# A change to a kernel

A Trainium2 kernel in Tile for eight cores. Each change is traced through the code before it is run; then its result is given, and at the end why.

## The inputs

From the reference program:

~~~python
kernel_name = 'mk_hybrid_d1_jaxref_r8_488964'
~~~

The reference program's inputs, by name, type and shape, before any split over the cores:

~~~text
L0_attn_a_x: bfloat16 [8, 256, 128]
L0_attn_a_Wq: bfloat16 [128, 128]
L0_attn_a_Wk: bfloat16 [128, 128]
L0_attn_a_Wv: bfloat16 [128, 128]
L0_attn_a_Wo: bfloat16 [128, 128]
L0_attn_a_bo: bfloat16 [128]
L0_attn_b_Wqkv: bfloat16 [384, 128]
L0_attn_b_bqkv: bfloat16 [384]
L0_attn_b_Wo: bfloat16 [128, 128]
L0_attn_b_bo: bfloat16 [128]
L0_ffn_router_w: bfloat16 [16, 128]
L0_ffn_bias: bfloat16 [16]
L0_ffn_gate_w: bfloat16 [16, 128, 128]
L0_ffn_up_w: bfloat16 [16, 128, 128]
L0_ffn_down_w: bfloat16 [16, 128, 128]
L0_ffn_sh_gate_w: bfloat16 [128, 256]
L0_ffn_sh_up_w: bfloat16 [128, 256]
L0_ffn_sh_down_w: bfloat16 [256, 128]
~~~

## The kernel

This version passes the check below.

~~~python
import numpy as np
import concourse.bass as bass
import concourse.tile as tile
from concourse import mybir
F32 = mybir.dt.float32
BF = mybir.dt.bfloat16
HF = mybir.dt.float16
ALU = mybir.AluOpType
ACT = mybir.ActivationFunctionType
AX = mybir.AxisListType
ET = mybir.EngineType
EXPS = "natural_log_exp_and_others"
SILUS = "silu_and_others"
ATT_ORDER = (
    "pkm:2 pqm:3 pk:4 k2v pq:6 q2a pv:6 k0v qua q0a q1p p1_10:7|p1_9:2 kua rr10 vba q3p p1_0:3|p1_2:5 "
    "p1_11:4 rr9 cp0 k3p cp2 rr11 k1p p1_8:6|p1_3:7 cp3 rr8 p1_1:3|p1_15:2 cp1 p1_7:5|p1_4:4 rr15 mt20:7 "
    "cp7 ma20w cp4 la0 p1_14:6|p1_5:3 cp5 rr14 p2_8:2|p1_6:5 ex8 p2_10:7|p2_9:4 lb0 ex9 mt31:3 lc0 cp6 "
    "ma31h lr0 p1_12:6|p2_11:2 p2_15:4 ex10 la1 ex11 mt00:3 p2_14:5 ma00w ex15 lb1 ex14 lc1 p2_2:7|p2_1:2 "
    "lr1 ex2 p1_13:3|p2_3:4 rr12 av10 ex1 mt10:5 p2_0:7 ma10w ex3 rr13 ex0 p2_6:6|p2_7:2|p2_4:5 mt30:4 "
    "ex6 p2_5:3 ma30h ex7 av2 ex4 ex5 p2_12:7|p2_13:6 av7 av9 av0 av6 ex12 av1 av4 av5 av15 ex13 av11 av3 "
    "av8 av12 av14 av13 "
).split()
FIRST = int(next(x for x in ATT_ORDER if x[:3] == "p1_").split(":")[0][3:]) // 4
FOLDS = sorted({x[2:4] for x in ATT_ORDER if x[:2] == "ma"})
NPIECE = 4
RS8 = float(1.0 / np.sqrt(8.0))
LAST_DOWN = 8
MOE_ORDER = (
    "pl:1 h5:2 tanh h1:3 silu5 u3:4 s2 h2:5 prA prB h3:6 silu1 red u1:7 mx0 u8:1 mx1 sc sk0 silu3 h6:2 sk1 "
    "h7:3 e0 e1 wv0 uc1 wv1 u2:6 tt3 silu2 ttp1 u6:7 rec silu6 u5:4 c41 c40 u7:5 tt2 uc5 cbt:2 tt6 uc7 ttp5 "
    "u0:6 silu7 g23v h0:4 h4:5 g22v uc8 h8:7 g26v ttp7 u4:3 silu4 g21v d2 d3 silu8 g25v d6 tt4 uc0 d5 ttp8 d1 "
    "g27v silu0 g24v d7 ttv0 d4 g28v d0 d8 "
).split()
def input_shard_spec():
    return {"L0_attn_a_x": (("core_a", "core_b", "hbm"), None, None)}
def _consts():
    import ml_dtypes
    p = np.arange(128)
    ident = np.eye(128, dtype=np.float32)
    causal = (np.arange(64)[None, :] >= (p % 64)[:, None]).astype(np.float32)
    blk = np.zeros((128, 16, 9), np.float32)
    blk[p, p // 8, :] = 1.0
    sel = (np.arange(16)[None, :] == (p % 32)[:, None]).astype(np.float32)
    hm = (((p // 8) % 4)[:, None] == np.arange(4)[None, :]).astype(np.float32)
    er = ((p % 32)[:, None] == (8 * ((np.arange(4) + 1) % 4))[None, :]).astype(np.float32)
    bfc = np.concatenate([ident, causal, blk.reshape(128, 144), sel], axis=1).astype(ml_dtypes.bfloat16)
    fc = np.concatenate([hm, hm / np.sqrt(8.0), er], axis=1).astype(np.float32)
    return bfc, fc
def kernel(tc, ins, outs):
    nc = tc.nc
    out = outs[0]
    V, S, G, T = nc.vector, nc.scalar, nc.gpsimd, nc.tensor
    bfc_np, fc_np = _consts()
    bfc_d = nc.inline_tensor(bfc_np, name="bfc")
    fc_d = nc.inline_tensor(fc_np, name="fcst")
    with tc.sbuf_pool(name="w", bufs=1) as wp, tc.sbuf_pool(name="act", bufs=1) as ap, tc.sbuf_pool(
        name="roll", bufs=4
    ) as rp, tc.psum_pool(name="ps", bufs=1) as pp:
        every = wp.tile([128, 8, 256], BF, name="every")
        res = pp.tile([128, 512], F32, tag="res", name="res")
        def bank(i, name, dt=F32):
            return pp.tile([128, 512 if dt == F32 else 1024], dt, tag=f"b{i}", name=name)
        dma = nc.sync.dma_start
        x0 = wp.tile([128, 2, 128], BF, name="x0")
        dma(x0[:], ins["L0_attn_a_x"][0].rearrange("(p c) d -> p c d", c=2))
        wa = wp.tile([128, 4, 128], BF, name="wa")
        bfc = wp.tile([128, 352], BF, name="bfc_s")
        dma(bfc[:], bfc_d[:])
        for i, k in ((1, "Wk"), (0, "Wq"), (2, "Wv"), (3, "Wo")):
            dma(wa[:, i, :], ins["L0_attn_a_" + k][:, :])
        ident = bfc[:, 0:128]
        causal = bfc[:, 128:192]
        blk = bfc[:, 192:336]
        sel = bfc[:, 336:352]
        fcst = wp.tile([128, 12], F32, name="fcst_s")
        dma(fcst[:], fc_d[:])
        hm = fcst[:, 0:4]
        hms = fcst[:, 4:8]
        er = fcst[:, 8:12]
        bo = wp.tile([1, 2, 128], BF, name="bo_s")
        dma(bo[:, 0, :], ins["L0_attn_a_bo"][:].unsqueeze(0))
        rw = wp.tile([16, 128], BF, name="rw")
        dma(rw[:], ins["L0_ffn_router_w"][:, :])
        rb = wp.tile([128, 16], BF, name="rb")
        dma(rb[:], ins["L0_ffn_bias"][:].unsqueeze(0).to_broadcast([128, 16]))
        gw = wp.tile([128, 18, 128], BF, name="gw")
        uw = wp.tile([128, 18, 128], BF, name="uw")
        dw = wp.tile([128, 18, 128], BF, name="dw")
        for t, k in ((gw, "sh_gate_w"), (uw, "sh_up_w")):
            dma(t[:, 0:2, :].rearrange("p e f -> p (e f)"), ins["L0_ffn_" + k][:, :])
        dma(dw[:, 0:2, :], ins["L0_ffn_sh_down_w"].rearrange("(e d) f -> d e f", e=2))
        wb = wp.tile([128, 4, 128], BF, name="wb")
        def experts(hf):
            sl = slice(2 + 8 * hf, 10 + 8 * hf)
            for t, k in ((gw, "gate_w"), (uw, "up_w")):
                dma(t[:, sl, :], ins["L0_ffn_" + k][8 * hf : 8 * hf + 8].rearrange("e d f -> d e f"))
            dma(
                dw[:, sl, :].rearrange("p (q k) d -> p q k d", q=2),
                ins["L0_ffn_down_w"][8 * hf : 8 * hf + 8].rearrange("e f d -> (e f) d").rearrange("(q p k) d -> p q k d", q=2, k=4),
            )
        dma(wb[:, 0:3, :], ins["L0_attn_b_Wqkv"].rearrange("(t p) i -> p t i", p=128))
        bqr = wp.tile([1, 384], BF, name="bqr")
        dma(
            bqr[:].rearrange("p (c h d) -> p c h d", c=3, h=16),
            ins["L0_attn_b_bqkv"].rearrange("(h c d) -> c h d", h=16, c=3, d=8).unsqueeze(0),
        )
        dma(wb[:, 3, :], ins["L0_attn_b_Wo"][:, :])
        experts(0)
        experts(1)
        dma(bo[:, 1, :], ins["L0_attn_b_bo"][:].unsqueeze(0))
        with tc.manual_schedule(engines={ET.PE, ET.Activation, ET.DVE, ET.Pool}):
            S.preload_act_table_set(EXPS)
            zer = wp.tile([128, 256], HF, name="zer")
            G.memset(zer[:], 0.0)
            eps = wp.tile([128, 1], F32, name="eps")
            G.memset(eps[:], 1e-5)
            one1 = wp.tile([1, 128], BF, name="one1")
            G.memset(one1[:], 1.0)
            va = wp.tile([128, 2, 16, 9], HF, name="va")
            G.memset(va[:], 1.0)
            identh = wp.tile([128, 128], HF, name="identh")
            vb = wp.tile([128, 2, 16, 9], HF, name="vb")
            Mj = {f: wp.tile([128, 2, 128], HF, name="M" + f) for f in FOLDS}
            rt = {}
            junk = {}
            def warm_bank(i):
                junk[0] = bank(i, "junk")
            def warm(n, w=256):
                for _ in range(n):
                    T.matmul(junk[0][:, 0:w], zer[:, 0:128], zer[:, 0:w], start=True, stop=True, skip_group_check=True)
            def late_memsets():
                G.memset(vb[:], 1.0)
                for f in FOLDS:
                    G.memset(Mj[f][:], 0.0)
                for tag in "bd":
                    rt[tag] = dict(
                        gs=ap.tile([128, 2, 8], F32, name="gs" + tag),
                        sm=ap.tile([128, 2, 17], F32, name="smk" + tag),
                        sc=ap.tile([128, 2, 17], F32, name="sc" + tag),
                    )
                    G.memset(rt[tag]["gs"][:], -1e30)
                    G.memset(rt[tag]["sm"][:], 1e30)
                    G.memset(rt[tag]["sc"][:], 2e-20)
            def layernorm(x, tag, banks, jb, natural=False, mid=None, post=None, fill=(0, 0, 0)):
                st = ap.tile([128, 2, 6], F32, name="st" + tag)
                mv = ap.tile([128, 2, 2], F32, name="mv" + tag)
                rs = ap.tile([128, 2], F32, name="rs" + tag)
                xc = ap.tile([128, 2, 128], HF, name="xc" + tag)
                xn = ap.tile([128, 2, 128], HF, name="xn" + tag)
                xT = ap.tile([128, 256], HF, name="xT" + tag)
                warm_bank(jb)
                for c in range(2):
                    V.bn_stats(st[:, c, :], x[c])
                for c in range(2):
                    V.bn_aggr(mv[:, c, :], st[:, c, :])
                S.activation(rs[:], mv[:, :, 1], ACT.Ln, bias=eps[:])
                S.activation(rs[:], rs[:], ACT.Exp, scale=-0.5)
                if post is not None:
                    post()
                for c in range(2):
                    V.tensor_scalar(xc[:, c, :], x[c], mv[:, c, 0:1], None, op0=ALU.subtract)
                if mid is not None:
                    mid()
                warm(fill[0])
                pt = [bank(banks[c], f"xt{c}", HF) for c in range(2)]
                for c in range(2):
                    V.tensor_scalar(xn[:, c, :], xc[:, c, :], rs[:, c : c + 1], None, op0=ALU.mult)
                    T.transpose(pt[c][:, 0:128], xn[:, c, :], identh[:])
                    warm(fill[1 + c])
                for c in range(2):
                    dst = xT[:].rearrange("p (t c) -> p c t", c=2)[:, c, :] if natural else xT[:, c * 128 : c * 128 + 128]
                    V.tensor_copy(dst, pt[c][:, 0:128])
                return xT
            resc = [res[:, 0:128], res[:, 128:256]]
            waT = wp.tile([128, 512], BF, name="waT")
            warm_bank(7)
            warm(8)
            pw = bank(1, "pw", BF)
            def wa_t(i):
                T.transpose(pw[:, i * 128 : i * 128 + 128], wa[:, i, :], ident)
            def a_mid():
                G.tensor_copy(identh[:], ident)
                wa_t(1)
                wa_t(0)
                S.copy(waT[:, 0:256], pw[:, 0:256])
            xT = layernorm([x0[:, 0, :], x0[:, 1, :]], "a", (2, 3), 7, natural=True, mid=a_mid, fill=(2, 0, 1))
            wa_t(2)
            T.matmul(res[:, 0:256], ident, x0[:].rearrange("p c d -> p (c d)"), start=True, stop=False, skip_group_check=True)
            S.copy(waT[:, 256:384], pw[:, 256:384])
            pk, pq, pvv = bank(4, "pk"), bank(5, "pq"), bank(6, "pv")
            T.matmul(pk[:, 0:256], waT[:, 128:256], xT[:], start=True, stop=True)
            T.matmul(pq[:, 0:256], waT[:, 0:128], xT[:], start=True, stop=True)
            for c in range(2):
                T.matmul(pvv[:, c * 128 : c * 128 + 128], xT[:, c * 128 : c * 128 + 128], waT[:, 256:384], start=True, stop=True)
            wa_t(3)
            T.matmul(
                res[:, 0:256].rearrange("p (c d) -> p c d", c=2),
                one1[:],
                bo[:, 0:1, :].to_broadcast([1, 2, 128]),
                start=False,
                stop=False,
                skip_group_check=True,
            )
            warm(4)
            rk = ap.tile([128, 256], HF, name="rk")
            ek = ap.tile([128, 256], HF, name="ek")
            mq = ap.tile([128, 256], HF, name="mq")
            eq = ap.tile([128, 256], HF, name="eq")
            kT = ap.tile([128, 256], HF, name="kTa")
            qT = ap.tile([128, 256], HF, name="qTa")
            ktok = ap.tile([128, 2, 128], HF, name="ktok")
            km = ap.tile([128, 4, 256], HF, name="km")
            S.activation(rk[:], pk[:, 0:256], ACT.Relu, scale=-1.0)
            V.tensor_scalar(mq[:], pq[:, 0:256], 0.0, None, op0=ALU.min)
            S.activation(ek[:], rk[:], ACT.Exp, scale=-1.0)
            S.activation(eq[:], mq[:], ACT.Exp)
            V.scalar_tensor_tensor(kT[:], pk[:, 0:256], 0.0, ek[:], op0=ALU.max, op1=ALU.add)
            V.scalar_tensor_tensor(qT[:], pq[:, 0:256], 0.0, eq[:], op0=ALU.max, op1=ALU.add)
            S.copy(waT[:, 384:512], pw[:, 384:512])
            S.activation(km[:, 3, :], kT[:], ACT.Identity, scale=hm[:, 3:4])
            for j in range(3):
                V.tensor_scalar(km[:, j, :], kT[:], hm[:, j : j + 1], None, op0=ALU.mult)
            pkt = bank(2, "pkt", HF)
            for c in range(2):
                T.transpose(pkt[:, c * 128 : c * 128 + 128], kT[:, c * 128 : c * 128 + 128], identh[:])
            warm(2)
            S.copy(ktok[:].rearrange("p c d -> p (c d)"), pkt[:, 0:256])
            S.copy(va[:, :, :, 0:8], pvv[:, 0:256].rearrange("p (c h d) -> p c h d", c=2, d=8))
            sbt = (3, 4, 5, 1)
            sbanks = [bank(sbt[b], f"sb{b}") for b in range(4)]
            sm = [ap.tile([128, 8, 64], HF, name=f"sm{b}") for b in range(4)]
            def scores(c):
                for j in (0, 1, 3, 2):
                    for par in range(2):
                        t0 = c * 128 + par * 64
                        for b in (3, 0, 2, 1):
                            T.matmul(
                                sbanks[b][64 * par : 64 * par + 64, (c * 4 + j) * 64 : (c * 4 + j) * 64 + 64],
                                km[32 * b : 32 * b + 32, j, t0 : t0 + 64],
                                qT[32 * b : 32 * b + 32, t0 : t0 + 64],
                                start=True,
                                stop=True,
                            )
            scores(0)
            scores(1)
            pst = bank(6, "pst")
            va2 = va[:].rearrange("p c h e -> p c (h e)")
            T.matmul(pst[:, 0:144], ktok[0:64, 0, :], va2[0:64, 0, :], start=True, stop=True)
            T.matmul(pst[:, 144:288], ktok[:, 0, :], va2[:, 0, :], start=True, stop=True)
            T.matmul(pst[:, 288:432], ktok[:, 0, :], va2[:, 0, :], start=True, stop=False)
            T.matmul(pst[:, 288:432], ktok[0:64, 1, :], va2[0:64, 1, :], start=False, stop=True)
            stt = ap.tile([128, 3, 144], HF, name="stt")
            smr = ap.tile([128, 4, 8, 64], HF, name="smr")
            cm4 = causal.unsqueeze(1).to_broadcast([128, 4, 64])
            def sbv(b, c):
                return sbanks[b][:, c * 256 : c * 256 + 256].rearrange("p (j e) -> p j e", j=4)
            def sbcopy(b, c):
                S.copy(smr[:, b, 4 * c : 4 * c + 4, :], sbv(b, c))
            def mask(eng, b, c, raw):
                src = smr[:, b, 4 * c : 4 * c + 4, :] if raw else sbv(b, c)
                eng.tensor_tensor(sm[b][:, 4 * c : 4 * c + 4, :], src, cm4, op=ALU.mult)
            def rows_of(par):
                return slice(64 * par, 64 * par + 64)
            def inter(c, par):
                T.matmul(
                    pav[c][par][rows_of(par), 0:144],
                    qT[:, c * 128 + par * 64 : c * 128 + par * 64 + 64],
                    stt[:, c * 2 + par - 1, :],
                    start=False,
                    stop=True,
                    skip_group_check=True,
                )
            def av_heads(b, c, first):
                for j in range(4):
                    h = 4 * b + j
                    for par in range(2):
                        T.matmul(
                            pav[c][par][rows_of(par), h * 9 : h * 9 + 9],
                            sm[b][rows_of(par), c * 4 + j, :],
                            va[rows_of(par), c, h, :],
                            start=(first and j == 0),
                            stop=True,
                            skip_group_check=True,
                        )
            for c in range(2):
                sbcopy(3, c)
                sbcopy(2, c)
                sbcopy(1, c)
            mask(V, 0, 0, False)
            mask(G, 3, 0, True)
            mask(V, 0, 1, False)
            mask(V, 2, 0, True)
            mask(V, 1, 0, True)
            V.tensor_tensor(
                stt[:],
                pst[:, 0:432].rearrange("p (c e) -> p c e", c=3),
                blk.unsqueeze(1).to_broadcast([128, 3, 144]),
                op=ALU.mult,
            )
            mask(G, 3, 1, True)
            mask(V, 2, 1, True)
            mask(V, 1, 1, True)
            den = ap.tile([128, 2, 16], F32, name="den")
            oa = ap.tile([128, 2, 16, 8], HF, name="oa")
            oT = ap.tile([128, 256], HF, name="oTa")
            pav = []
            pvs = []
            ot = {}
            def den_ops(c):
                for par in range(2):
                    r = rows_of(par)
                    V.tensor_scalar(den[r, c, :], pvs[c][par][r, :, 8], 1e-5, None, op0=ALU.add)
            def oa_ops(c):
                for par in range(2):
                    r = rows_of(par)
                    V.tensor_tensor(
                        oa[r, c], pvs[c][par][r, :, 0:8], den[r, c, :].unsqueeze(2).to_broadcast([64, 16, 8]), op=ALU.mult
                    )
                ot[c] = bank((2, 7)[c], f"ot{c}", HF)
                T.transpose(ot[c][:, 0:128], oa[:, c].rearrange("p h d -> p (h d)"), identh[:])
            for c in range(2):
                pav.append([bank((2, 3)[c], f"pav{c}0"), bank((7, 5)[c], f"pav{c}1")])
                pvs.append([pav[c][par][:, 0:144].rearrange("p (h e) -> p h e", h=16) for par in range(2)])
            for b, c in ((0, 0), (2, 0), (3, 0), (1, 0), (0, 1)):
                av_heads(b, c, b == 0)
            inter(0, 1)
            av_heads(2, 1, False)
            av_heads(3, 1, False)
            inter(1, 0)
            inter(1, 1)
            av_heads(1, 1, False)
            warm_bank(6)
            warm(1)
            den_ops(0)
            V.reciprocal(den[:, 0, :], den[:, 0, :])
            oa_ops(0)
            den_ops(1)
            V.reciprocal(den[:, 1, :], den[:, 1, :])
            V.tensor_copy(oT[:, 0:128], ot[0][:, 0:128])
            wbT = wp.tile([128, 512], BF, name="wbT")
            rwT = wp.tile([128, 16], BF, name="rwT")
            pwb = bank(4, "wtb", BF)
            for i in range(4):
                T.transpose(pwb[:, i * 128 : i * 128 + 128], wb[:, i, :], ident)
            T.transpose(pwb[:, 512:528], rw[:], ident[0:16, 0:16])
            warm(3)
            oa_ops(1)
            V.tensor_copy(oT[:, 128:256], ot[1][:, 0:128])
            S.copy(
                wbT[:, 0:384].rearrange("p (c h d) -> p c h d", c=3, d=8),
                pwb[:, 0:384].rearrange("p (h c d) -> p c h d", c=3, d=8),
            )
            S.copy(wbT[:, 384:512], pwb[:, 384:512])
            S.copy(rwT[:], pwb[:, 512:528])
            late_memsets()
            rb2 = wp.tile([128, 2, 16], F32, name="rb2")
            for c in range(2):
                G.tensor_scalar(rb2[:, c, :], rb[:], 2.0, 3.0, op0=ALU.mult, op1=ALU.add)
            warm(2)
            oTc = oT[:].rearrange("p (t c) -> p c t", c=2)
            for c in range(2):
                T.matmul(resc[c], oTc[:, c, :], waT[:, 384:512], start=False, stop=True, skip_group_check=True)
            wbm = wp.tile([128, 2, 128], BF, name="wbm")
            G.memset(wbm[:], 0.0)
            bqm = wp.tile([1, 2, 128], BF, name="bqm")
            G.memset(bqm[:], 0.0)
            for t, d in ((wbm, wbT[:, 0:256]), (bqm, bqr[:, 0:256])):
                dv = t[:].rearrange("p c (b j e) -> p c b j e", b=4, j=4)[:, :, :, FIRST, :]
                sv = d.rearrange("p (c b j e) -> p c b j e", c=2, b=4, j=4)[:, :, :, FIRST, :]
                G.tensor_copy(dv, sv)
            G.memset(bqm[:].rearrange("p c (b j e) -> p c b j e", b=4, j=4)[:, 1, :, (FIRST + 1) % 4, 0:1], 1.0)
            zc = wp.tile([128, 1], F32, name="zc")
            G.memset(zc[:], 0.0)
            zcol = zc[:]
            def moe(tag, mid, fill):
                R = rt[tag]
                xT = layernorm(resc, "m" + tag, (6, 7), 5, mid=mid, post=lambda: S.preload_act_table_set(SILUS), fill=fill)
                ph, pu, aa, gg, gc, us = {}, {}, {}, {}, {}, {}
                def w_of(w, i, k):
                    if i == 0:
                        return w[:, k, :]
                    lo = 2 + 4 * ((i - 1) // 2)
                    kk = 2 * ((i - 1) % 2) + k
                    return w[:, lo : lo + 4, :].rearrange("p e f -> p (e f)")[:, kk::4]
                def h_mm(i, bk):
                    ph[i] = bank(bk[0], "ph")
                    for k in range(2):
                        T.matmul(ph[i][:, k * 256 : k * 256 + 256], w_of(gw, i, k), xT[:], start=True, stop=True)
                def u_mm(i, bk):
                    pu[i] = bank(bk[0], "pu")
                    for k in range(2):
                        T.matmul(pu[i][:, k * 256 : k * 256 + 256], w_of(uw, i, k), xT[:], start=True, stop=True)
                def silu(i):
                    aa[i] = rp.tile([128, 512], HF, name="a_silu", bufs=9)
                    S.activation(aa[i][:], ph[i][:], ACT.Silu)
                def u_copy(i):
                    us[i] = rp.tile([128, 512], HF, name="u_act", bufs=8)
                    S.copy(us[i][:], pu[i][:])
                def tt(i, eng):
                    gg[i] = rp.tile([128, 512], HF, name="g_act", bufs=9)
                    eng.tensor_tensor(gg[i][:], aa[i][:], (us[i] if i in us else pu[i])[:], op=ALU.mult)
                pcb, cb = {}, {}
                def cb_t(bk):
                    t = bank(bk[0], "pcb", HF)
                    for q in range(4):
                        pcb[q] = t[:, q * 256 : q * 256 + 256]
                        for c in range(2):
                            for j in range(4):
                                T.transpose(
                                    pcb[q][32 * j : 32 * j + 32, c * 128 : c * 128 + 128],
                                    cw[:, c, 4 * q + j : 4 * q + j + 1].to_broadcast([128, 32]),
                                    identh[:],
                                )
                def cb_copy(q):
                    cb[q] = rp.tile([128, 256], HF, name="cb", bufs=4)
                    S.copy(cb[q][:], pcb[q])
                def g2(i, eng):
                    gc[i] = rp.tile([128, 512], HF, name="g2", bufs=8)
                    q = (i - 1) // 2
                    src = cb[q][:] if eng is G else pcb[q]
                    eng.tensor_tensor(
                        gc[i][:].rearrange("p (k t) -> p k t", k=2),
                        gg[i][:].rearrange("p (k t) -> p k t", k=2),
                        src.unsqueeze(1).to_broadcast([128, 2, 256]),
                        op=ALU.mult,
                    )
                def down(i):
                    g = gg[i] if i == 0 else gc[i]
                    for k in range(2):
                        for c in range(2):
                            T.matmul(
                                resc[c],
                                g[:, k * 256 + c * 128 : k * 256 + c * 128 + 128],
                                dw[:, 2 * i + k, :],
                                start=False,
                                stop=(i == LAST_DOWN and k == 1),
                                skip_group_check=True,
                            )
                gs, smk, sc = R["gs"], R["sm"], R["sc"]
                th = ap.tile([128, 2, 16], F32, name="th" + tag)
                s2 = ap.tile([128, 8, 2, 4], F32, name="s2" + tag)
                prs = ap.tile([128, 8, 6], F32, name="prs" + tag)
                m8 = ap.tile([128, 2, 8], F32, name="m8" + tag)
                e8 = ap.tile([128, 2, 8], F32, name="e8" + tag)
                wv = ap.tile([128, 2, 17], F32, name="wv" + tag)
                ws = ap.tile([128, 2], F32, name="ws" + tag)
                cw = ap.tile([128, 2, 16], HF, name="cw" + tag)
                def routing(step):
                    if step == "s2":
                        V.tensor_tensor(
                            s2[:],
                            th[:].rearrange("p c (g a) -> p (c g) a", a=4).unsqueeze(2).to_broadcast([128, 8, 2, 4]),
                            rb2[:].rearrange("p c (g a) -> p (c g) a", a=4).unsqueeze(2).to_broadcast([128, 8, 2, 4]),
                            op=ALU.add,
                        )
                    elif step in ("prA", "prB"):
                        s2f = s2[:].rearrange("p g r a -> p g (r a)")
                        lo, w, sh = (0, 4, 1) if step == "prA" else (4, 2, 2)
                        V.tensor_tensor(prs[:, :, lo : lo + w], s2f[:, :, 0:w], s2f[:, :, sh : sh + w], op=ALU.add)
                    elif step == "red":
                        V.tensor_reduce(gs[:, :, 0:4], prs[:].rearrange("p (c g) s -> p c g s", c=2), axis=AX.X, op=ALU.max)
                    elif step == "rec":
                        V.reciprocal(ws[:], ws[:])
                    else:
                        c = int(step[-1])
                        step = step[:-1]
                        if step == "mx":
                            V.max(m8[:, c, :], gs[:, c, :])
                        elif step == "sk":
                            V.scalar_tensor_tensor(
                                smk[:, c, 0:16].rearrange("p (g a) -> p g a", a=4),
                                gs[:, c, 0:4].unsqueeze(2).to_broadcast([128, 4, 4]),
                                m8[:, c, 1:2],
                                s2[:, 4 * c : 4 * c + 4, 0, :],
                                op0=ALU.is_ge,
                                op1=ALU.mult,
                            )
                        elif step == "e":
                            V.max(e8[:, c, :], smk[:, c, 0:16])
                        elif step == "wv":
                            V.scalar_tensor_tensor(
                                wv[:, c, :],
                                smk[:, c, :],
                                e8[:, c, 3:4],
                                sc[:, c, :],
                                op0=ALU.is_ge,
                                op1=ALU.mult,
                                accum_out=ws[:, c : c + 1],
                            )
                        else:
                            V.tensor_scalar(
                                cw[:, c, :],
                                wv[:, c, 0:16],
                                ws[:, c : c + 1],
                                2.5,
                                op0=ALU.mult,
                                op1=ALU.mult,
                            )
                for item in MOE_ORDER:
                    name, _, bk = item.partition(":")
                    bk = [int(x) for x in bk.split(",")] if bk else []
                    if name == "pl":
                        pl = bank(bk[0], "pl")
                        for c in range(2):
                            T.matmul(pl[:, c * 16 : c * 16 + 16], xT[:, c * 128 : c * 128 + 128], rwT[:], start=True, stop=True)
                    elif name == "tanh":
                        S.activation(th[:], pl[:, 0:32].rearrange("p (c e) -> p c e", c=2), ACT.Tanh, scale=0.5)
                    elif name == "sc":
                        S.activation(sc[:, :, 0:16], th[:], ACT.Identity, bias=1.0)
                    elif name.startswith("cbt"):
                        cb_t(bk)
                    elif name.startswith("cb"):
                        cb_copy(int(name[2:]))
                    elif name.startswith("silu"):
                        silu(int(name[4:]))
                    elif name.startswith("tt"):
                        tt(int(name[-1]), G if name[2] == "p" else V)
                    elif name.startswith("uc"):
                        u_copy(int(name[2:]))
                    elif name.startswith("g2"):
                        g2(int(name[2]), G if name[3] == "p" else V)
                    elif name[0] == "h":
                        h_mm(int(name[1:]), bk)
                    elif name[0] == "u":
                        u_mm(int(name[1:]), bk)
                    elif name[0] == "d":
                        down(int(name[1:]))
                    else:
                        routing(name)
                if tag == "b":
                    S.preload_act_table_set(EXPS)
            moe("b", None, (7, 0, 1))
            pb, pr = {}, {}
            def bias_mm(name, bk):
                i = 0 if name[1] == "q" else 1
                lhs = bqm[:, i, :] if name[2:] else bqr[:, 128 * i : 128 * i + 128]
                pb[name] = bank(int(bk), name)
                T.matmul(
                    pb[name][:, 0:256], lhs, one1[:, 0:1].to_broadcast([1, 256]), start=True, stop=False, skip_group_check=True
                )
                if name == "pq":
                    T.matmul(
                        pb["pq"][:, 256:512].rearrange("p (c d) -> p c d", c=2),
                        one1[:],
                        bqr[:, 256:384].unsqueeze(1).to_broadcast([1, 2, 128]),
                        start=False,
                        stop=False,
                        skip_group_check=True,
                    )
            for item in ATT_ORDER[:6]:
                name, _, bk = item.partition(":")
                if name in ("pq", "pk", "pqm", "pkm"):
                    bias_mm(name, bk)
            xT = layernorm(resc, "c", (5, 7), 1, fill=(8, 0, 1))
            kj = ap.tile([128, 4, 256], HF, name="kj")
            qj = ap.tile([128, 4, 256], HF, name="qj")
            q2 = ap.tile([128, 4, 256], HF, name="q2")
            pav = bank(1, "pavb")
            tree = {
                j: [ap.tile([128, nb, 2, w], HF, name=f"tr{j}_{w}") for w in ((256, 128, 64, 32) if nb == 4 else (256, 128, 64))]
                for j, nb in ((j, sum(f"cp{4 * j + b}" in ATT_ORDER for b in range(4))) for j in range(4))
                if nb
            }
            ku = ap.tile([128, 256], HF, name="ku")
            qu = ap.tile([128, 256], HF, name="qu")
            def evac_whole(kind, act):
                dst, src = (qu if kind == "q" else ku)[:], pb["p" + kind][:, 0:256]
                if kind == "k":
                    (S.copy if act else V.tensor_copy)(dst, src)
                elif act:
                    S.activation(dst, src, ACT.Copy, scale=RS8)
                else:
                    V.tensor_scalar(dst, src, RS8, None, op0=ALU.mult)
            def evac_masked(kind, j, eng):
                src, dst, add = (qu, qj, zcol) if kind == "q" else (ku, kj, er[:, j : j + 1])
                if kind == "q" and eng is V:
                    V.tensor_scalar(dst[:, j, :], src[:], hm[:, j : j + 1], None, op0=ALU.mult)
                else:
                    eng.tensor_scalar(dst[:, j, :], src[:], hm[:, j : j + 1], add, op0=ALU.mult, op1=ALU.add)
            def evac(kind, j, act):
                dst = (qj if kind == "q" else kj)[:, j, :]
                if j == FIRST:
                    src = pb[f"p{kind}m"][:, 0:256]
                    if kind == "q" and act:
                        S.activation(dst, src, ACT.Copy, scale=RS8)
                    elif kind == "q":
                        V.tensor_scalar(dst, src, RS8, None, op0=ALU.mult)
                    else:
                        (S.copy if act else V.tensor_copy)(dst, src)
                elif kind == "q":
                    if act:
                        S.activation(dst, pb["pq"][:, 0:256], ACT.Copy, scale=hms[:, j : j + 1])
                    else:
                        V.tensor_scalar(dst, pb["pq"][:, 0:256], hms[:, j : j + 1], None, op0=ALU.mult)
                elif act:
                    S.activation(dst, pb["pk"][:, 0:256], ACT.Identity, bias=er[:, j : j + 1], scale=hm[:, j : j + 1])
                else:
                    V.tensor_scalar(dst, pb["pk"][:, 0:256], hm[:, j : j + 1], er[:, j : j + 1], op0=ALU.mult, op1=ALU.add)
            def score(kind, n, half):
                j, b = n // 4, n % 4
                rows = slice(32 * b, 32 * b + 32)
                t = pb[kind + str(n)]
                cols = slice(half * 256, half * 256 + 256)
                blk_ = slice(half * 128, half * 128 + 128)
                if kind == "p1_":
                    T.matmul(t[:, cols], qj[rows, j, blk_], kj[rows, j, :], start=True, stop=True)
                else:
                    T.matmul(t[:, cols], kj[rows, j, blk_], q2[rows, j, :], start=True, stop=True)
            def neg_max(n):
                j, b = n // 4, n % 4
                col = 32 * b + 8 * ((j + 1) % 4)
                src = pb["p1_" + str(n)][:].rearrange("p (c k) -> p c k", c=2)
                f = f"{j}{b // 2}" if f"{j}1" in FOLDS else f"{j}0"
                V.tensor_reduce(Mj[f][:, :, col], src, axis=AX.X, op=ALU.max, negate=True)
            def av_b(n):
                j, b = n // 4, n % 4
                h = 4 * b + j
                for c in range(2):
                    for kt in range(2):
                        T.matmul(
                            pav[:, c * 144 + h * 9 : c * 144 + h * 9 + 9],
                            pr[n][:, kt, c * 128 : c * 128 + 128],
                            vb[:, kt, h, :],
                            start=(kt == 0),
                            stop=(kt == 1),
                            skip_group_check=True,
                        )
            def split(tok):
                m = 3 if tok[:3] in ("p1_", "p2_") else 2
                return tok[:m], tok[m:]
            for item in ATT_ORDER:
                toks = [x.partition(":") for x in item.split("|")]
                for tok, _, bk in toks:
                    if bk and tok not in ("pq", "pk", "pqm", "pkm", "pv"):
                        pb[tok] = bank(int(bk), tok, HF if tok[:2] == "mt" else F32)
                name = toks[0][0]
                head, arg = split(name)
                if name in ("pq", "pk", "pqm", "pkm"):
                    i = 0 if name[1] == "q" else 1
                    lhs = wbm[:, i, :] if name[2:] else wbT[:, 128 * i : 128 * i + 128]
                    if name not in pb:
                        bias_mm(name, toks[0][2])
                    T.matmul(pb[name][:, 0:256], lhs, xT[:], start=False, stop=True, skip_group_check=True)
                elif name == "pv":
                    pvb = pb["pq"][:, 256:512]
                    for c in range(2):
                        cs = slice(c * 128, c * 128 + 128)
                        T.matmul(pvb[:, cs], xT[:, cs], wbT[:, 256:384], start=False, stop=True, skip_group_check=True)
                    T.matmul(
                        res[:, 0:256].rearrange("p (c d) -> p c d", c=2),
                        one1[:],
                        bo[:, 1:2, :].to_broadcast([1, 2, 128]),
                        start=False,
                        stop=False,
                        skip_group_check=True,
                    )
                elif name[:2] == "vb":
                    vsrc = pb["pq"][:, 256:512].rearrange("p (c h d) -> p c h d", c=2, d=8)
                    (S.copy if name[2] == "a" else V.tensor_copy)(vb[:, :, :, 0:8], vsrc)
                elif name[0] in "kq" and name[1].isdigit():
                    if name[2] in "sp":
                        evac_masked(name[0], int(name[1]), V if name[2] == "s" else G)
                    else:
                        evac(name[0], int(name[1]), name[2] == "a")
                elif name[:2] in ("ku", "qu"):
                    evac_whole(name[0], name[2] == "a")
                elif head in ("p1_", "p2_"):
                    for half in range(2):
                        for tok, _, _ in toks:
                            hd, n = split(tok)
                            score(hd, int(n), half)
                elif head == "cp":
                    n = int(arg)
                    S.copy(tree[n // 4][0][:, n % 4], pb["p1_" + arg][:].rearrange("p (c k) -> p c k", c=2))
                elif head in ("la", "lb", "lc"):
                    a, o = tree[int(arg)]["abc".index(head[1]) :][:2]
                    w = o.shape[3]
                    V.tensor_tensor(o[:], a[:, :, :, 0:w], a[:, :, :, w : 2 * w], op=ALU.max)
                elif head == "lr":
                    j = int(arg)
                    nb = tree[j][0].shape[1]
                    off = 8 * ((j + 1) % 4)
                    dst = Mj[f"{j}0"][:, :, off : 32 * (nb - 1) + off + 1 : 32].rearrange("p c b -> p b c")
                    V.tensor_reduce(dst, tree[j][-1][:], axis=AX.X, op=ALU.max, negate=True)
                elif head == "rr":
                    neg_max(int(arg))
                elif head == "mt":
                    for c in range(2):
                        T.transpose(pb[name][:, c * 128 : c * 128 + 128], Mj[arg][:, c, :], identh[:])
                elif head == "ma":
                    j = int(arg[0])
                    r = slice(0, 128) if arg[2] == "w" else slice(64 * int(arg[1]), 64 * int(arg[1]) + 64)
                    V.tensor_tensor(q2[r, j, :], qj[r, j, :], pb["mt" + arg[:2]][r, 0:256], op=ALU.add)
                elif head == "ex":
                    n = int(arg)
                    pr[n] = rp.tile([128, 2, 256], HF, name="pr", bufs=16)
                    S.activation(pr[n][:], pb["p2_" + arg][:].rearrange("p (k q) -> p k q", k=2), ACT.Exp)
                elif head == "av":
                    av_b(int(arg))
            warm_bank(5)
            warm(3)
            rden = ap.tile([128, 2, 4, 4], F32, name="rden")
            ob = ap.tile([128, 2, 4, 4, 8], HF, name="ob")
            pv = pav[:, 0:288].rearrange("p (c b j e) -> p c b j e", c=2, b=4, j=4)
            for c in range(2):
                V.reciprocal(rden[:, c], pv[:, c, :, :, 8])
            for c in range(2):
                V.tensor_tensor(
                    ob[:, c],
                    pv[:, c, :, :, 0:8],
                    rden[:, c].unsqueeze(3).to_broadcast([128, 4, 4, 8]),
                    op=ALU.mult,
                )
            oT = ap.tile([128, 256], HF, name="oTb")
            ot = [bank(6 + c, f"otb{c}", HF) for c in range(2)]
            for c in range(2):
                T.transpose(ot[c][:, 0:128], ob[:, c].rearrange("p b j d -> p (b j d)"), identh[:])
            warm(1)
            for c in range(2):
                V.tensor_copy(oT[:, c * 128 : c * 128 + 128], ot[c][:, 0:128])
                T.matmul(resc[c], oT[:, c * 128 : c * 128 + 128], wbT[:, 384:512], start=False, stop=True, skip_group_check=True)
            moe("d", None, (8, 0, 1))
            mine = ap.tile([128, 2, 128], BF, name="mine")
            S.copy(mine[:].rearrange("p c d -> p (c d)"), res[:, 0:256])
        mf = mine[:].rearrange("p c d -> p (c d)")
        parts = [slice(i * 128 // NPIECE, (i + 1) * 128 // NPIECE) for i in range(NPIECE)]
        with tc.collective(replica_groups=[list(range(8))], shared_outs=[every[:]], sems=NPIECE) as cc:
            incs = []
            for r, sem in zip(parts, cc.sems):
                incs.append(cc.remote_dma_broadcast_einops(every[r], mf[r], remote_sem=sem, repeat="R p f -> S p R f"))
            for r, sem, inc in zip(parts, cc.sems, incs):
                cc.wait_inc(sem, inc, acquire=[every[r]])
        for r in parts:
            dma(out.rearrange("r (p c) d -> p r (c d)", c=2)[r], every[r])
~~~

## The check

Each version is built for the chip and then run in the instruction-level simulator with its race detector on. The run must end, and the outputs must be finite and agree with the reference within bounds. A version can fail by a data race, a semaphore race, a deadlock, NaN or inf, wrong values, a read of memory that it has not written, or a refusal by the build. The simulator fills memory that was never written with NaN and refuses most reads of bytes that still belong to an earlier tile. Tile gives a tile its slot at its first write; tiles of one tag take their slots in the order in which the code first writes them, while other ready work may be reordered; a deadlock over slots is found when the kernel is built.

## Change 1, to the kernel above

~~~diff
--- before.py
+++ after.py
@@ -12,13 +12,13 @@
 EXPS = "natural_log_exp_and_others"
 SILUS = "silu_and_others"
 ATT_ORDER = (
-    "pkm:2 pqm:3 pk:4 k2v pq:6 q2a pv:6 k0v qua q0a q1p p1_10:7|p1_9:2 kua rr10 vba q3p p1_0:3|p1_2:5 "
-    "p1_11:4 rr9 cp0 k3p cp2 rr11 k1p p1_8:6|p1_3:7 cp3 rr8 p1_1:3|p1_15:2 cp1 p1_7:5|p1_4:4 rr15 mt20:7 "
-    "cp7 ma20w cp4 la0 p1_14:6|p1_5:3 cp5 rr14 p2_8:2|p1_6:5 ex8 p2_10:7|p2_9:4 lb0 ex9 mt31:3 lc0 cp6 "
-    "ma31h lr0 p1_12:6|p2_11:2 p2_15:4 ex10 la1 ex11 mt00:3 p2_14:5 ma00w ex15 lb1 ex14 lc1 p2_2:7|p2_1:2 "
-    "lr1 ex2 p1_13:3|p2_3:4 rr12 av10 ex1 mt10:5 p2_0:7 ma10w ex3 rr13 ex0 p2_6:6|p2_7:2|p2_4:5 mt30:4 "
-    "ex6 p2_5:3 ma30h ex7 av2 ex4 ex5 p2_12:7|p2_13:6 av7 av9 av0 av6 ex12 av1 av4 av5 av15 ex13 av11 av3 "
-    "av8 av12 av14 av13 "
+    "pqm:3 pkm:2 pk:4 q2v pq:6 k2a k0v qua p1_9:7 q1a q3p q0s pv:6 rr9 kua vba p1_11:3|p1_2:2|p1_8:5 k1p "
+    "p1_0:4 rr11 cp2 p1_10:6 k3p p1_3:7 cp0 rr8 p1_4:2 p1_1:3 cp3 p1_15:4 rr10 p1_5:5 cp1 p1_14:7 rr15 "
+    "cp4 mt20:6 p1_7:3 ma20w cp5 rr14 cp7 p2_9:2|p2_10:4|p2_8:6 la0 ex8 mt31:5 ma31h ex9 lb0 "
+    "p1_6:7|p2_11:3 cp6 lc0 p2_15:6|p2_14:5 lr0 ex11 la1 ex14 mt00:2 av11 ma00w ex15 lb1 ex10 lc1 "
+    "p2_3:7|p2_2:3|p1_13:5|p1_12:2 p2_1:6 lr1 ex3 rr12 ex2 mt10:4 p2_0:7 ma10w ex1 rr13 ex0 "
+    "p2_5:2|p2_6:3|p2_7:4 mt30:6 ex5 av8 ma30h p2_4:5 ex6 ex7 p2_12:7|p2_13:2 av5 ex4 av15 av3 av9 av2 "
+    "av7 ex12 av14 av10 av6 av1 ex13 av4 av12 av0 av13 "
 ).split()
 FIRST = int(next(x for x in ATT_ORDER if x[:3] == "p1_").split(":")[0][3:]) // 4
 FOLDS = sorted({x[2:4] for x in ATT_ORDER if x[:2] == "ma"})
@@ -547,8 +547,10 @@
                         stop=False,
                         skip_group_check=True,
                     )
-            for item in ATT_ORDER[:6]:
+            for item in ATT_ORDER:
                 name, _, bk = item.partition(":")
+                if name[:3] == "p1_":
+                    break
                 if name in ("pq", "pk", "pqm", "pkm"):
                     bias_mm(name, bk)
             xT = layernorm(resc, "c", (5, 7), 1, fill=(8, 0, 1))
~~~

### Trace

1. The hunks in order.
 - Hunk 1 rewrites `ATT_ORDER`. It changes the order of the attention-b steps and their PSUM banks (tags b2 to b7). It also swaps evacuators: `q2v`, `k2a`, `q1a` and `q0s` replace `k2v`, `q2a`, `q1p` and `q0a`. Groups of three and four tokens joined by `|` appear. `FIRST`, `FOLDS` and `tree` are derived from this list.
 - Hunk 2 changes the early bias loop from `ATT_ORDER[:6]` to the whole list, with a break at the first item that starts with `p1_`. It touches `pb`, tags b2, b3, b4 and b6, and `bqm`/`bqr`.

2. Derived constants. The first `p1_` item is `p1_9:7`, so `split(":")[0][3:]` is "9" and `FIRST` = 9//4 = 2. Before it was 10//4 = 2. The `bqm`/`wbm` head selection and the 1.0 at `(FIRST + 1) % 4` are therefore unchanged. The `ma` items are 20w, 31h, 00w, 10w and 30h, so `FOLDS` is {00, 10, 20, 30, 31} as before. `cp0` to `cp3` and `cp4` to `cp7` all appear, so `tree` has j = 0 and j = 1 with nb = 4.

3. Completeness. p1 lists 9, 11, 2, 8, 0, 10, 3, 4, 1, 15, 5, 14, 7, 6, 13, 12: sixteen. p2 lists 9, 10, 8, 11, 15, 14, 3, 2, 1, 0, 5, 6, 7, 4, 12, 13: sixteen. ex lists 8, 9, 11, 14, 15, 10, 3, 2, 1, 0, 5, 6, 7, 4, 12, 13: sixteen, matching `pr` with `bufs=16`. av lists 11, 8, 5, 15, 3, 9, 2, 7, 14, 10, 6, 1, 4, 12, 0, 13: sixteen. No head is lost or doubled.

4. Bias loop. It visits `pqm:3 pkm:2 pk:4 q2v pq:6 k2a k0v qua` and breaks at `p1_9:7`. `bias_mm` runs for pqm (b3), pkm (b2), pk (b4) and pq (b6). Could a bank still be held by `moe("b")`? b3 held u4, read by `tt4`. b2 held `pcb`, last read by `g28v`. b4 held h0, read by `silu0`. b6 held u0, read by `uc0`. All of these come earlier in the code. The layernorm that follows takes b5, b7 and b1, so none is shared. In the main loop `if name not in pb` is false for all four names, so no bias is added twice.

5. Accumulation in the pq bank. The bias on columns 0:256 has `start=True`, which clears the bank's bits. The v bias on 256:512 has `start=False` and overwrites. The pq matmul then adds onto 0:256. New here: `qua` and `q1a` read 0:256 before `pv` adds to 256:512, while that second group is still open. Does a read in between harm the sum? The Trainium skill's PSUM page says that ScalarE and VectorE leave the written bits alone and that hardware allows a synchronised read in the middle of a group. The pq half is already finished by its `stop=True` matmul, and these matmuls carry `skip_group_check=True`. Access to the bank by ScalarE and TensorE within one tensor is ordered by Tile. No `start=True` enters b6 before `vba` reads 256:512: `p1_9` goes to b7 and `p1_10:6` comes after `vba`.

6. Evacuations and their sources.
 - `q2v` goes to `evac("q", 2, False)`. With j == FIRST it reads pqm, whose matmul was just issued, and multiplies by RS8 on VectorE.
 - `k2a` is `S.copy` of pkm.
 - `k0v` scales pk with `hm` and adds `er`; pk's matmul precedes it.
 - `qua` writes `qu` from pq.
 - `q1a` reads pq with scale `hms[:, 1:2]`.
 - `q3p` and `q0s` follow `qua`. `q0s` reaches `V.tensor_scalar(dst[:, j, :], src[:], hm[:, j : j + 1], None, op0=ALU.mult)`. Its tensors are both SBUF fp16 and it has one fp32 pointer scalar, which is legal. `qu` already carries RS8, so `hm` rather than `hms` is the right mask and the scale is applied once.
 - `kua` precedes `k1p` and `k3p`, which read `ku` from SBUF on GpSimd, so GpSimd reads no PSUM.

7. Producers before scores.
 - `p1_9` needs qj/kj 2: q2v and k2a.
 - `p1_2` needs j = 0: q0s and k0v.
 - `p1_4` needs j = 1: q1a and k1p, both earlier.
 - `p1_15` needs j = 3: q3p and k3p, both earlier.
 Each is written earlier in the code, so none reads an unwritten slice.

8. Bank tenants, each new one against the last reader of the old one.
 - b2: pkm (k2a), p1_2 (cp2), p1_4 (cp4), p2_9 (ex9), mt00 (ma00w), p1_12 (rr12), p2_5 (ex5), p2_13.
 - b3: pqm (q2v), p1_11 (rr11), p1_1 (cp1), p1_7 (cp7), p2_11 (ex11), p2_2 (ex2), p2_6.
 - b4: pk (k0v, kua), p1_0 (cp0), p1_15 (rr15), p2_10 (ex10), mt10 (ma10w), p2_7.
 - b5: xt0, p1_8 (rr8), p1_5 (cp5), mt31 (ma31h), p2_14 (ex14), p1_13 (rr13), p2_4 (ex4), then junk.
 - b6: pq (vba), p1_10 (rr10), mt20 (ma20w), p2_8 (ex8), p2_15 (ex15), p2_1 (ex1), mt30 (ma30h), then otb0.
 - b7: xt1, p1_9 (rr9), p1_3 (cp3), p1_14 (rr14), p1_6 (cp6), p2_3 (ex3), p2_0 (ex0), p2_12 (ex12), then otb1.
 In every pair the reader stands before the next tenant's first write. Every wait therefore points backward in code order, and no slot cycle can close.

9. Maxima and folds.
 - `mt20` needs rr8 to rr11: all before it.
 - `mt31` needs rr14 and rr15: before. `neg_max(15)` gives `f` = "31" and column 96, and `neg_max(14)` gives column 64.
 - `mt00` follows `la0 lb0 lc0 lr0`; `la0` follows cp0 to cp3.
 - `mt10` follows `la1 lb1 lc1 lr1`; `la1` comes after `cp6`, the last of its four copies.
 - `mt30` follows rr12 and rr13.
 - `ma31h` writes q2 rows 64:128 before p2_15/p2_14, and `ma30h` rows 0:64 before p2_12/p2_13. `ma20w`, `ma00w` and `ma10w` precede their p2 scores.

10. Grouped scores. `p2_3:7|p2_2:3|p1_13:5|p1_12:2` uses row tiles 96, 64, 32 and 0, one bank each. The tensor engine's different row tiles of one tiling mode must not write one bank and quadrant at the same time; the two halves of one token share both bank and row tile. `hd` is taken per token, so the mixed p2/p1 group chooses its operands correctly. The three-token groups, (3, 2, 5), (2, 4, 6) and (2, 3, 4), have distinct banks too.

11. The av order. `av11` now writes `pavb` (b1) first. Each pair starts at kt = 0 and adds at kt = 1 straight after, in its own nine columns. A later `start=True` clears bits only, not finished data, so the order does not matter. Every `exN` precedes its `avN`: `ex4` before `av4`, `ex12` before `av12`, `ex13` before `av13`. `vb` is filled by `vba` long before.

12. Weighing. No fault was found. The riskiest new access is the read of pq by `qua`/`q1a` while the v half of bank 6 is still open. It is closed by the `skip_group_check=True` on these matmuls and by the absence of any `start=True` in that bank until `vba` has read it. The forecast is a pass.

Verdict before the run: it passes the check (chance of passing: 93 in 100).

### Result

The version passed the check.

## Why change 1 passed

A near version deadlocked:

~~~text
concourse.bass_interp.DeadlockException: Deadlock detected!
Tile xt1_757 (needed by I-761, InstMatmult from kernel.py::168) is waiting for a slot of tag 'b7' of pool 'ps' (bufs=1); all of that tag's slots are held by pq_730.
If the tiles on a line above must be live at the same time, raise bufs= for their tag or give some of them another tag.
Core 0, ins I-762, InstMatmult from kernel.py::130 deadlocked waiting for instruction I-761, InstMatmult from kernel.py::168 to start in instruction I-762
Core 0, ins I-764, InstTensorCopy from kernel.py::172 deadlocked waiting for instruction I-761, InstMatmult from kernel.py::168 to complete in instruction I-764
[cut]
~~~

From that version to this one:

~~~diff
--- before.py
+++ after.py
@@ -13,10 +13,10 @@
 SILUS = "silu_and_others"
 ATT_ORDER = (
-    "pqm:2 pkm:3 pk:4 q2v pq:7 k2a k0v qua p1_9:6 q1a q3p q0s pv:7 rr9 kua vba p1_11:2|p1_2:3|p1_8:5 k1p "
-    "p1_0:4 rr11 cp2 p1_10:7 k3p p1_3:6 cp0 rr8 p1_4:3 p1_1:2 cp3 p1_15:4 rr10 p1_5:5 cp1 p1_14:6 rr15 "
-    "cp4 mt20:7 p1_7:2 ma20w cp5 rr14 cp7 p2_9:3|p2_10:4|p2_8:7 la0 ex8 mt31:5 ma31h ex9 lb0 "
-    "p1_6:6|p2_11:2 cp6 lc0 p2_15:7|p2_14:5 lr0 ex11 la1 ex14 mt00:3 av11 ma00w ex15 lb1 ex10 lc1 "
-    "p2_3:6|p2_2:2|p1_13:5|p1_12:3 p2_1:7 lr1 ex3 rr12 ex2 mt10:4 p2_0:6 ma10w ex1 rr13 ex0 "
-    "p2_5:3|p2_6:2|p2_7:4 mt30:7 ex5 av8 ma30h p2_4:5 ex6 ex7 p2_12:6|p2_13:3 av5 ex4 av15 av3 av9 av2 "
+    "pqm:3 pkm:2 pk:4 q2v pq:6 k2a k0v qua p1_9:7 q1a q3p q0s pv:6 rr9 kua vba p1_11:3|p1_2:2|p1_8:5 k1p "
+    "p1_0:4 rr11 cp2 p1_10:6 k3p p1_3:7 cp0 rr8 p1_4:2 p1_1:3 cp3 p1_15:4 rr10 p1_5:5 cp1 p1_14:7 rr15 "
+    "cp4 mt20:6 p1_7:3 ma20w cp5 rr14 cp7 p2_9:2|p2_10:4|p2_8:6 la0 ex8 mt31:5 ma31h ex9 lb0 "
+    "p1_6:7|p2_11:3 cp6 lc0 p2_15:6|p2_14:5 lr0 ex11 la1 ex14 mt00:2 av11 ma00w ex15 lb1 ex10 lc1 "
+    "p2_3:7|p2_2:3|p1_13:5|p1_12:2 p2_1:6 lr1 ex3 rr12 ex2 mt10:4 p2_0:7 ma10w ex1 rr13 ex0 "
+    "p2_5:2|p2_6:3|p2_7:4 mt30:6 ex5 av8 ma30h p2_4:5 ex6 ex7 p2_12:7|p2_13:2 av5 ex4 av15 av3 av9 av2 "
     "av7 ex12 av14 av10 av6 av1 ex13 av4 av12 av0 av13 "
 ).split()
@@ -548,6 +548,8 @@
                         skip_group_check=True,
                     )
-            for item in ATT_ORDER[:6]:
+            for item in ATT_ORDER:
                 name, _, bk = item.partition(":")
+                if name[:3] == "p1_":
+                    break
                 if name in ("pq", "pk", "pqm", "pkm"):
                     bias_mm(name, bk)
~~~

The riskiest place is the bank of `pq`. `bias_mm` gives `pq` its slot before `layernorm(resc, "c", (5, 7), 1, ...)`, and the readers that free it (`qua`, `q1a`, `kua`-independent `vba` on the v half) all follow matmuls on that layernorm's `xT`. So a bias tile written early must not use tags b5, b7 or b1. That rule follows from the code together with one slot per tag (`bufs=1`).

Here the four early tiles are `pqm:3`, `pkm:2`, `pk:4` and `pq:6`, and none is on those tags. `pq:6` is the token that keeps it right.

The near version had `pq:7`. The message names both sides: `xt1_757` waits for tag 'b7', "all of that tag's slots are held by pq_730". `pq` could be released only after matmuls that read `xT`, and `xT` needs `xt1`, so the cycle closes.

Between the two versions, banks 2 and 3 are exchanged, and 6 and 7 likewise, throughout `ATT_ORDER`. The loop edit does not matter to this: `ATT_ORDER[:6]` is `pqm pkm pk q2v pq k2a` in the near version, which already holds all four bias names, and the break at `p1_` visits the same four. This token-by-token reading is not run separately. Tile's slot deadlock yields no program, so nothing of the near version reaches a chip.

The trace in hindsight. Step 4 decided it: "The layernorm that follows takes b5, b7 and b1, so none is shared", which is exactly the condition that the near version broke with `pq:7`. Step 8's tenant chains recount correctly for b2 to b7. Step 3's four counts of sixteen hold, as do the row tiles 96, 64, 32 and 0 of step 10. The pass settles, for the simulator, the doubt of step 5 about reading `pq` columns 0:256 before `pv` adds to 256:512. On a chip that rests on the PSUM page, which allows a synchronised read in mid-group. No step leaned on left-out lines.

To carry over. When a reordering moves tiles that are first written before a layernorm but read only after its output, check that their `bufs=1` bank tags differ from every tag the layernorm itself takes.
